# Image-prompt softmax taken relative to its last token: narrower score tables, difference columns and a fixed zero column

A Trainium2 kernel in raw Bass, reviewed for correctness before it was run.

## The reference

~~~python
import numpy as np
import jax
import jax.numpy as jnp
def _softmax(x, axis=-1):
    return jax.nn.softmax(x, axis=axis)
def _gelu(x):
    return jax.nn.gelu(x, approximate=True)
def _silu(x):
    return jax.nn.silu(x)
def _sigmoid(x):
    return jax.nn.sigmoid(x)
def _layernorm(x, axis=-1, eps=1e-05):
    m = jnp.mean(x, axis=axis, keepdims=True)
    v = jnp.var(x, axis=axis, keepdims=True)
    return (x - m) / jnp.sqrt(v + eps)
def _scatter_add(tgt, idx, src, axis=0):
    return tgt.at[idx].add(src)
def _segment_sum(src, seg, n):
    return jax.ops.segment_sum(src, seg, n)
kernel_name = 'mk_xattn_seq_d1_seqx_r4_8824ba'
def setup_inputs(seed: int=0):
    np.random.seed(seed)
    _w = jnp.asarray
    def _rec_inputs():
        import jax
        import jax.numpy as jnp
        _rk = jax.random.key(seed)
        x = -0.000719 + 1.001 * jax.random.normal(jax.random.fold_in(_rk, 1), (8, 512, 320), jnp.float32)
        _lenS = 512 - jax.random.randint(jax.random.fold_in(_rk, 7), (8,), 0, max(1, 512 // 4) + 1, jnp.int32)
        _lenS2 = 64 - jax.random.randint(jax.random.fold_in(_rk, 8), (8,), 0, max(1, 64 // 4) + 1, jnp.int32)
        _ctx_2048P = jax.random.normal(jax.random.fold_in(_rk, 11), (8, 16, 512), jnp.float32)
        _ctx_2048c = jax.random.dirichlet(jax.random.fold_in(_rk, 511), 0.3 * jnp.ones((16,), jnp.float32), (8, 64))
        _ctx_2048t = jnp.einsum('bsk,bkd->bsd', _ctx_2048c, _ctx_2048P)
        _ctx_2048t = _ctx_2048t * jax.lax.rsqrt(jnp.mean(jnp.square(_ctx_2048t)) + 1e-12) * 0.953939
        ctx_2048 = 0.00257118 + 0.99863 * (_ctx_2048t + 0.3 * jax.random.normal(jax.random.fold_in(_rk, 611), (8, 64, 512), jnp.float32))
        fside_S_0 = jax.random.uniform(jax.random.fold_in(_rk, 12), (512,), jnp.float32, 0.0, 0.999706)
        return (x, ctx_2048, fside_S_0)
    x, ctx_2048, fside_S_0 = _rec_inputs()
    def _L0_xattn_setup():
        import jax, jax.numpy as jnp
        import numpy as np
        HEADS = 20
        NUM_TOKENS = 4
        IP_SCALE = 1.0
        SEM_SCALE = 0.5
        RESCALE = 1.0
        EPS = 1e-12
        def _l2norm(x, axis=-1):
            n = jnp.sqrt(jnp.sum(x * x, axis=axis, keepdims=True))
            return x / jnp.maximum(n, EPS)
        key = jax.random.key(seed)
        ks = jax.random.split(key, 10)
        B, S, C = (2, 256, 320)
        T, E = (81, 512)
        inp = {'hidden_states': jax.random.normal(ks[0], (B, S, C), jnp.float32), 'encoder_hidden_states': jax.random.normal(ks[1], (B, T, E), jnp.float32), 'spatial_mask': jax.random.uniform(ks[2], (S,), jnp.float32), 'W_q': jax.random.normal(ks[3], (C, C), jnp.float32) * C ** (-0.5), 'W_k': jax.random.normal(ks[4], (E, C), jnp.float32) * E ** (-0.5), 'W_v': jax.random.normal(ks[5], (E, C), jnp.float32) * E ** (-0.5), 'W_k_ip': jax.random.normal(ks[6], (E, C), jnp.float32) * E ** (-0.5), 'W_v_ip': jax.random.normal(ks[7], (E, C), jnp.float32) * E ** (-0.5), 'W_out': jax.random.normal(ks[8], (C, C), jnp.float32) * C ** (-0.5), 'b_out': jnp.zeros((C,), jnp.float32)}
        return inp
    _L0_xattn_all = _L0_xattn_setup()
    _L0_xattn_in = {k: v for k, v in _L0_xattn_all.items() if k in ('W_q', 'W_k', 'W_v', 'W_k_ip', 'W_v_ip', 'W_out', 'b_out')}
    del _L0_xattn_all
    return {'x': x, 'ctx_2048': ctx_2048, 'fside_S_0': fside_S_0, 'L0_xattn_W_q': _L0_xattn_in['W_q'], 'L0_xattn_W_k': _L0_xattn_in['W_k'], 'L0_xattn_W_v': _L0_xattn_in['W_v'], 'L0_xattn_W_k_ip': _L0_xattn_in['W_k_ip'], 'L0_xattn_W_v_ip': _L0_xattn_in['W_v_ip'], 'L0_xattn_W_out': _L0_xattn_in['W_out'], 'L0_xattn_b_out': _L0_xattn_in['b_out']}
def reference(x, ctx_2048, fside_S_0, L0_xattn_W_q, L0_xattn_W_k, L0_xattn_W_v, L0_xattn_W_k_ip, L0_xattn_W_v_ip, L0_xattn_W_out, L0_xattn_b_out):
    import jax
    import jax.numpy as jnp
    def _L0_xattn_ref(hidden_states, encoder_hidden_states, spatial_mask, W_q, W_k, W_v, W_k_ip, W_v_ip, W_out, b_out):
        import jax, jax.numpy as jnp
        import numpy as np
        HEADS = 20
        NUM_TOKENS = 4
        IP_SCALE = 1.0
        SEM_SCALE = 0.5
        RESCALE = 1.0
        EPS = 1e-12
        def _l2norm(x, axis=-1):
            n = jnp.sqrt(jnp.sum(x * x, axis=axis, keepdims=True))
            return x / jnp.maximum(n, EPS)
        B, S, C = hidden_states.shape
        H = HEADS
        Dh = C // H
        attn_scale = Dh ** (-0.5)
        residual = hidden_states
        text_ehs = encoder_hidden_states[:, :-NUM_TOKENS]
        ip_ehs = encoder_hidden_states[:, -NUM_TOKENS:]
        def heads(x):
            return x.reshape(B, -1, H, Dh).transpose(0, 2, 1, 3)
        q = heads(hidden_states @ W_q)
        k_t = heads(text_ehs @ W_k)
        v_t = heads(text_ehs @ W_v)
        scores_t = jnp.einsum('bhsd,bhtd->bhst', q, k_t) * attn_scale
        probs_t = jax.nn.softmax(scores_t, axis=-1)
        text_out = jnp.einsum('bhst,bhtd->bhsd', probs_t, v_t)
        text_out = text_out.transpose(0, 2, 1, 3).reshape(B, S, C)
        k_ip = heads(ip_ehs @ W_k_ip)
        v_ip = heads(ip_ehs @ W_v_ip)
        attn_scores = jnp.einsum('bhsd,bhnd->bhsn', q, k_ip) * attn_scale
        qsem = jnp.einsum('bhst,bte->bhse', probs_t, text_ehs)
        qsem = _l2norm(qsem)
        ip_n = _l2norm(ip_ehs)
        sem = jnp.einsum('bhse,bne->bhsn', qsem, ip_n)
        sem = jax.lax.stop_gradient(sem)
        fused = attn_scores + SEM_SCALE * sem
        probs_ip = jax.nn.softmax(fused, axis=-1)
        probs_ip = probs_ip * spatial_mask[None, None, :, None]
        ip_out = jnp.einsum('bhsn,bhnd->bhsd', probs_ip, v_ip)
        ip_out = ip_out.transpose(0, 2, 1, 3).reshape(B, S, C)
        out = text_out + IP_SCALE * ip_out
        out = out @ W_out + b_out
        out = out + residual
        return out / RESCALE
    x = _L0_xattn_ref(x, ctx_2048, fside_S_0, L0_xattn_W_q, L0_xattn_W_k, L0_xattn_W_v, L0_xattn_W_k_ip, L0_xattn_W_v_ip, L0_xattn_W_out, L0_xattn_b_out)
    return x
_drawn_inputs = setup_inputs
def setup_inputs(seed=0):
    import zlib
    import numpy as np
    out = dict(_drawn_inputs(seed))
    spreads = {'L0_xattn_b_out': (0.0, 0.1)}
    factors = {}
    for name, (base, spread) in spreads.items():
        noise = np.random.default_rng([zlib.crc32(name.encode()), seed]).standard_normal(out[name].shape)
        drawn = base * np.exp(spread * noise) if base else spread * noise
        out[name] = jnp.asarray(drawn.astype(out[name].dtype))
    for name, factor in factors.items():
        out[name] = (out[name] * factor).astype(out[name].dtype)
    return out
~~~

## The kernel before

This version passed the check below.

Parts that the change does not touch are left out, as marked.

~~~python
import math
from contextlib import ExitStack
import concourse.bass as bass
from concourse import mybir
F32 = mybir.dt.float32
F32R = mybir.dt.float32r
ALU = mybir.AluOpType
ACT = mybir.ActivationFunctionType
AX_X = mybir.AxisListType.X
P = 128
HEADS = 20
NIP = 4
SEM_SCALE = 0.5
EPS = 1e-12
GROUP = 4
DMA = 16
def xattn_kernel(nc, x, ctx_tokens, ip_mask, w_q, w_k, w_v, w_k_ip, w_v_ip, w_out, b_out, out):
    B, S, C = x.shape
    _, TOK, E = ctx_tokens.shape
    T = TOK - NIP
    D = C // HEADS
    SCALE = D ** -0.5
    TILES = S // P
    HALVES = TILES // 2
    HALF = 2 * P
    GROUPS = HEADS // GROUP
    UNITS = TILES * GROUPS
    GROWS = GROUP * D
    EC = E // P
    QC = -(-C // P)
    QROWS = [min(P, C - P * m) for m in range(QC)]
    PAIRS = B // 2
    TABW = TOK + D + 1
    FINW = NIP + D + 1
    ALL_UNITS, ALL_TILES, ALL_HALVES = B * UNITS, B * TILES, B * HALVES
    XRING, YRING, SRING, ARING = 5, TILES, TILES, TILES
    ERING, TRING = 5, 4
    SLEAD, LEAD, TLEAD = 4, 3, 2
    HPC = P // D
    NDIF = NIP - 1
    IPCOLS = HEADS * NDIF
    MASK_COL, ONE_COL = C + IPCOLS, C + IPCOLS + QC
    OUT_ROWS = ONE_COL + 1 - 2 * P
    KM_STEPS, GV_STEPS = GROUPS, 6
    SINGLE = ALL_TILES - TILES
    POST = [(t, 2) for t in range(0, SINGLE, 2)] + [(t, 1) for t in range(SINGLE, ALL_TILES)]
    assert TOK * 2 == P and C == 2 * P + 64 and GROWS * 2 == P and B == 8 and TILES == 4
    assert ONE_COL + 1 == QC * P
    es = ExitStack()
    with es:
        def sb(name, shape, dt=F32):
            return es.enter_context(nc.sbuf_tensor(name, shape, dt))
        def pb(name, shape):
            return es.enter_context(nc.psum_tensor(name, shape, F32))
        def sem(name):
            return es.enter_context(nc.semaphore(name))
# ... lines 57 to 60 left out
        place_used = {}
        def again(place, *shape):
            start = place_used.get(place.name, 0)
            place_used[place.name] = start + math.prod(shape)
# ... lines 65 to 103 left out
        ctx_lo = sb("ctx_lo", [P, EC, B * TOK], F32R)
        tab = sb("tab", [P, 2, HEADS, TABW])
        xh = sb("xh", [P, QC, HALF], F32R)
        xl = sb("xl", [P, QC - 1, HALF], F32R)
        qs = sb("qs", [P, 2, GROUPS, HALF], F32R)
        q_full = sb("q_full", [P, QC - 1, HALF])
        q_rest = sb("q_rest", [P, HALF])
        negmax = sb("negmax", [P, ERING, GROUP])
        e_sb = sb("e_sb", [P, ERING, GROUP * TOK])
        eT = again(place_w, TRING, 2 * P)
        junk = again(place_ctxT, 2, GROUP, TOK)
        quad = sb("quad", [P, TILES, HEADS])
        sip = sb("sip", [P, SRING, HEADS, NIP])
        fin = sb("fin", [P, TILES, HEADS, FINW])
        guard = again(place_ctxT, TILES, HEADS)
        quadc = again(place_ctxT, TILES, HEADS)
        rsum = again(place_ctxT, TILES, HEADS)
        lnq = again(place_ctxT, TILES, HEADS)
        rnorm = again(place_ctxT, TILES, HEADS)
        semn = again(place_wq, TILES, HEADS, NIP)
        fused = again(place_wq, TILES, HEADS, NIP)
        ipmax = again(place_ctxT, TILES, HEADS)
        ipd = again(place_wq, TILES, HEADS, NIP)
        ipe = again(place_ctxT, TILES, HEADS, NIP)
        ipsum = again(place_ctxT, TILES, HEADS)
        iprec = again(place_ctxT, TILES, HEADS)
        ipw = sb("ipw", [P, TILES, HEADS])
        mixed = sb("mixed", [P, ARING, QC * P])
        attnT = sb("attnT", [P, QC * P], F32R)
        attnT_low = sb("attnT_low", [P, QC * P], F32R)
        y_sb = again(place_w, YRING, C)
        sc_ps = pb("sc_ps", [P, 2, 512])
# ... lines 136 to 138 left out
        BANKS = [sc_ps[:, 0, :], sc_ps[:, 1, :], et_ps[:, 0, :], et_ps[:, 1, :], gv_ps[:, 0, :], gv_ps[:, 1, :]]
# ... lines 140 to 151 left out
        k_hi, k_lo, v_copied, g_copied, vip_made = (
            sem("k_hi"), sem("k_lo"), sem("v_copied"), sem("g_copied"), sem("vip_made"))
        wo_hi_made, wo_lo_made, u_lo_made = sem("wo_hi_made"), sem("wo_lo_made"), sem("u_lo_made")
        u_hi_made = sem("u_hi_made")
        ctx_hi_made, ctx_lo_made = sem("ctx_hi_made"), sem("ctx_lo_made")
        wv_hi_made, wv_lo_made, wk_hi_made, wk_lo_made = sem("wv_hi_made"), sem("wv_lo_made"), sem("wk_hi_made"), sem("wk_lo_made")
        u_copied, wq_hi_made, wq_lo_made = sem("u_copied"), sem("wq_hi_made"), sem("wq_lo_made")
        wq_pair_made = sem("wq_pair_made")
        u_shared, u_placed = sem("u_shared"), [sem(f"u_placed{b}") for b in range(B)]
        xT_done, xT_hi, xT_lo = sem("xT_done"), sem("xT_hi"), sem("xT_lo")
        q_done, q_hi, q_lo = sem("q_done"), sem("q_hi"), sem("q_lo")
        q_copied, q_part, q_split, q_rested = sem("q_copied"), sem("q_part"), sem("q_split"), sem("q_rested")
        ip_dif_made = sem("ip_dif_made")
        pool_turn = sem("pool_turn")
        km_made, tab_made = sem("km_made"), sem("tab_made")
        scores_done, max_done, exp_done = sem("scores_done"), sem("max_done"), sem("exp_done")
        eT_done, eT_copied = sem("eT_done"), sem("eT_copied")
        gv_done, quad_done, fin_copied = sem("gv_done"), sem("quad_done"), sem("fin_copied")
        guard_made, quadc_made, rsum_made = sem("guard_made"), sem("quadc_made"), sem("rsum_made")
        lnq_made = sem("lnq_made")
        rnorm_made, semn_made, fused_made = sem("rnorm_made"), sem("semn_made"), sem("fused_made")
        attn_made, ipmax_made, ipd_made, ipe_made = (
            sem("attn_made"), sem("ipmax_made"), sem("ipd_made"), sem("ipe_made"))
        ipsum_made, iprec_made, ipw_made, pip_made = (
            sem("ipsum_made"), sem("iprec_made"), sem("ipw_made"), sem("pip_made"))
# ... lines 177 to 179 left out
        LAST_ATTN, LAST_IP, LAST_OUT = BANKS[0], BANKS[1][:, 0:P], BANKS[2][:, 0:C]
# ... lines 181 to 200 left out
        HALF_UNITS = UNITS // HALVES
        MISC = {}
# ... lines 203 to 218 left out
        MISC_ORDER = [("x", 0, 0), ("x", 1, 0), ("q", 0, 0), ("q", 1, 0), ("q", 2, 0), ("v", 0, 0), ("x", 0, 1), ("x", 1, 1)]
# ... lines 220 to 230 left out
        K_BANKS, U_BANKS = (5, 4, 3), (3, 4, 5, 3, 4)
# ... lines 232 to 236 left out
        def _(sp):
# ... lines 238 to 243 left out
            sp.dma_start(wk, w_k.rearrange("(c p) n -> p c n", p=P)).then_inc(in_wk, DMA)
            sp.dma_start(wkip, w_k_ip.rearrange("(c p) n -> p c n", p=P)).then_inc(in_wkip, DMA)
            def load_square(nat, w, loaded, copies):
                sp.dma_start(nat[:, 0:QC - 1], w[0:2 * P, :].rearrange("(c p) n -> p c n", p=P)).then_inc(loaded, DMA)
# ... lines 248 to 263 left out
            place_u(0)
            sp.dma_start(u_nat[0:64], w_out[2 * P:C, :].unsqueeze(1).to_broadcast([64, B, C])).then_inc(u_shared, DMA)
            sp.dma_start(u_nat[127:128], b_out.rearrange("(a b c) -> a b c", a=1, b=1).to_broadcast([1, B, C])).then_inc(u_shared, DMA)
            for t in range(ALL_TILES):
                sp.wait_ge(y_made, t + 1)
# ... lines 269 to 277 left out
        def _(pool):
# ... lines 279 to 284 left out
            pool.wait_ge(consts_step, 2)
            g.affine_select(out=head_of_row[:], in_=head_of_row[:], compare_op=ALU.is_ge, fill=0.0, base=0,
                            pattern=[[-D, HPC]], channel_multiplier=1).then_inc(consts_step, 1)
            pool.wait_ge(consts_step, 3)
            g.affine_select(out=head_of_row[:], in_=head_of_row[:], compare_op=ALU.is_ge, fill=0.0, base=D - 1,
                            pattern=[[D, HPC]], channel_multiplier=-1).then_inc(consts_step, 1)
            pool.wait_ge(consts_step, 4)
            g.tensor_copy(group_mask[0:64], head_of_row[0:64, 0:GROUP]).then_inc(consts_made, 1)
            pool.wait_ge(consts_made, 1)
            g.tensor_copy(group_mask[64:P], head_of_row[64:P, GROUP:HPC]).then_inc(consts_made, 1)
            pool.wait_ge(consts_made, 2)
            g.memset(neg_half[:], -0.5).then_inc(consts_made, 1)
            g.memset(e_sb[:].rearrange("p r (h t) -> p (r h) t", t=TOK)[:, :, T:TOK], 0.0).then_inc(zeros_made, 1)
            pool.wait_ge(consts_made, 3)
            pool.wait_ge(ip_step, 2)
            g.tensor_tensor(ip_rn[:], ip_ssc[:], neg_half[0:B * NIP, 0:1], ALU.pow).then_inc(ip_rn_made, 1)
            pool.wait_ge(zeros_made, 2)
            pool.wait_ge(ip_rn_made, 1)
            for par in range(2):
                for r in range(2):
                    g.memset(tab[64 * r:64 * r + T, par, r::2, TABW - 1:TABW], 1.0).then_inc(zeros_made, 1)
                    pool.wait_ge(zeros_made, 3 + 2 * par + r)
            def km_step(b, c):
                g.tensor_tensor(
                    km[:, b % 2, c].rearrange("p s (j t) -> p s j t", t=TOK),
                    ktok[:, :, c, TOK * b:TOK * b + TOK].unsqueeze(2).to_broadcast([P, 2, GROUP, TOK]),
                    group_mask[:].unsqueeze(1).unsqueeze(3).to_broadcast([P, 2, GROUP, TOK]),
                    ALU.mult).then_inc(km_made, 1)
            def tab_step(b, n):
                r, pair = n % 2, b // 2
                src = 64 * (b % 2)
                rows = slice(64 * r, 64 * r + T)
                if n < 4:
                    h0 = 10 * (n // 2) + r
                    g.tensor_copy(tab[rows, b % 2, h0:h0 + 9:2, 0:TOK],
                                  g_sb[src:src + T, pair, :].unsqueeze(1).to_broadcast([T, 5, TOK])).then_inc(tab_made, 1)
                else:
                    v = v_sb[src:src + T, pair, :].rearrange("p (h d) -> p h d", d=D)
                    g.tensor_copy(tab[rows, b % 2, r::2, TOK:TOK + D], v[:, r::2, :]).then_inc(tab_made, 1)
                pool.wait_ge(tab_made, GV_STEPS * b + n + 1)
                pool.sem_inc(pool_turn, 1)
            pool.wait_ge(wq_hi_made, 1)
            g.tensor_copy(wq_pair[:, :, 0:64], wq_hi[:, :, 2 * P:C]).then_inc(wq_pair_made, 1)
            pool.wait_ge(wq_lo_made, 1)
            g.tensor_copy(wq_pair[:, :, 64:P], wq_lo[:, :, 2 * P:C]).then_inc(wq_pair_made, 1)
            pool.wait_ge(zeros_made, 6)
            pool.wait_ge(g_copied, 2)
            for n in range(GV_STEPS):
                if n == 4:
                    pool.wait_ge(v_copied, 1)
                tab_step(0, n)
# ... lines 336 to 339 left out
            pool.wait_ge(in_mask, DMA)
            g.tensor_copy(mixed[:, :, MASK_COL:ONE_COL], mask_sb[:].unsqueeze(2).to_broadcast([P, ARING, QC])).then_inc(consts_made, 1)
            g.memset(mixed[:, :, ONE_COL:ONE_COL + 1], 1.0).then_inc(consts_made, 1)
            def builds(t, part):
                b, s = divmod(t, TILES)
# ... lines 345 to 354 left out
                if k == 5:
                    pool.wait_ge(fused_made, t // 2)
                    pool.sem_inc(pool_turn, 1)
                if k == 6:
# ... lines 359 to 365 left out
            def split_q(half, m):
                pool.wait_ge(*q_copied_at(m, half))
                done = 4 * (QC - 1) * (half - 1) + 4 * m
                for a in range(2):
                    own, other = slice(64 * a, 64 * a + 64), slice(64 - 64 * a, P - 64 * a)
                    c = 2 * m + a
                    g.tensor_copy(qs[own, half % 2, c, :], q_full[own, m, :]).then_inc(q_part, 1)
                    pool.wait_ge(q_part, done + 2 * a + 1)
                    g.tensor_tensor(qs[other, half % 2, c, :], q_full[own, m, :], qs[own, half % 2, c, :].bitcast(F32),
                                    ALU.subtract).then_inc(q_part, 1)
                    pool.wait_ge(q_part, done + 2 * a + 2)
                pool.sem_inc(q_split, 1)
            def normalize(g):
                n, tiles = POST[g][1], ring(g)
                pool.wait_ge(rsum_made, g + 1)
                nc.gpsimd.tensor_tensor(
                    mixed[:, tiles, 0:C].rearrange("p t (h d) -> p t h d", d=D), fin[:, tiles, :, NIP:NIP + D],
                    rsum[:, tiles].unsqueeze(3).to_broadcast([P, n, HEADS, D]), ALU.mult).then_inc(attn_made, 1)
            def fuse(g):
                n, tiles = POST[g][1], ring(g)
                pool.wait_ge(rnorm_made, g + 1)
                nc.gpsimd.tensor_tensor(semn[:, tiles], fin[:, tiles, :, 0:NIP],
                                        rnorm[:, tiles].unsqueeze(3).to_broadcast([P, n, HEADS, NIP]), ALU.mult).then_inc(semn_made, 1)
                pool.wait_ge(semn_made, g + 1)
                nc.gpsimd.tensor_tensor(fused[:, tiles], semn[:, tiles], sip[:, tiles], ALU.add).then_inc(fused_made, 1)
            def centre(g):
                n, tiles = POST[g][1], ring(g)
                pool.wait_ge(ipmax_made, g + 1)
                nc.gpsimd.tensor_tensor(ipd[:, tiles], fused[:, tiles], ipmax[:, tiles].unsqueeze(3).to_broadcast([P, n, HEADS, NIP]),
                                        ALU.subtract).then_inc(ipd_made, 1)
            def weigh(g):
                (t, n), tiles = POST[g], ring(g)
                pool.wait_ge(iprec_made, g + 1)
                pool.sem_inc(pool_turn, 1)
                nc.gpsimd.tensor_tensor(ipw[:, tiles], iprec[:, tiles],
                                        mask_sb[:, t % TILES:t % TILES + n].unsqueeze(2).to_broadcast([P, n, HEADS]),
                                        ALU.mult).then_inc(ipw_made, 1)
                pool.wait_ge(ipw_made, g + 1)
                nc.gpsimd.tensor_tensor(
                    mixed[:, tiles, C:C + IPCOLS].rearrange("p t (h n) -> p t h n", n=NDIF), ipe[:, tiles, :, 0:NDIF],
                    ipw[:, tiles].unsqueeze(3).to_broadcast([P, n, HEADS, NDIF]), ALU.mult).then_inc(pip_made, 1)
            def half(h):
                before = h > 0
# ... lines 409 to 431 left out
        def _(act):
            nc.scalar.preload_act_table_set("natural_log_exp_and_others")
            def x_hi(half, n):
                act.wait_ge(xT_done, 2 * half + n + 1)
                ps = mi_ps[:, misc_bank(("x", n, half)), :]
                if n == 0:
                    nc.scalar.copy(xh[:, 0:2, :], ps.rearrange("p (c t) -> p c t", c=2)).then_inc(xT_hi, 1)
                else:
                    nc.scalar.copy(xh[0:64, 2, :], ps[64:P, 0:HALF]).then_inc(xT_hi, 1)
            def copy_q(half, m):
                act.wait_ge(q_done, QC * half + m + 1)
                if half > 1:
                    act.wait_ge(*q_split_at(m, half - 1))
                nc.scalar.copy(q_full[:, m, :], mi_ps[:, misc_bank(("q", m, half)), 0:HALF]).then_inc(q_copied, 1)
            def q_high(half, m):
                act.wait_ge(q_done, QC * half + m + 1)
# ... lines 448 to 450 left out
                last.then_inc(q_hi, 1)
            def exps(u):
                slot, bank = u % ERING, u % 2
                act.wait_ge(max_done, u + 1)
                for j in range(GROUP):
                    last = nc.scalar.activation(e_sb[:, slot, TOK * j:TOK * j + T], sc_ps[:, bank, TOK * j:TOK * j + T],
                                                ACT.Exp, bias=negmax[:, slot, j:j + 1])
                last.then_inc(exp_done, 1)
            def copy_fin(u):
                t, c = divmod(u, GROUPS)
                act.wait_ge(quad_done, u + 1)
                ps = gv_ps[:, u % 2, 0:GROUP * TABW].rearrange("p (h w) -> p h w", w=TABW)
                nc.scalar.copy(fin[:, t % TILES, GROUP * c:GROUP * c + GROUP, :], ps[:, :, TOK - NIP:TABW]).then_inc(fin_copied, 1)
            def copy_eT(u):
                act.wait_ge(eT_done, u + 1)
                nc.scalar.copy(eT[:, u % TRING, :], et_ps[:, u % 2, 0:2 * P]).then_inc(eT_copied, 1)
            for q in range(PAIRS):
                if q % 2 == 0:
                    act.wait_ge(pre_ctxT, q + 1)
                    nc.scalar.copy(ctxT[:, :, P * q:P * q + P],
                                   BANKS[q].rearrange("p (c t) -> p c t", c=EC)).then_inc(ctxT_act, 1)
                else:
                    act.wait_ge(ctxT_dve, q // 2 + 1)
                nc.scalar.copy(ctxM[:, :, P * q:P * q + P].rearrange("p c (b t) -> p c b t", t=TOK)[:, :, :, 0:T],
                               BANKS[q].rearrange("p (c b t) -> p c b t", b=2, t=TOK)[:, :, :, 0:T]).then_inc(ctxM_text, 1)
            x_hi(0, 0)
            x_hi(0, 1)
            act.wait_ge(ctxT_act, 2)
            act.wait_ge(ctxT_dve, 2)
            nc.scalar.copy(ctx_hi, ctxT).then_inc(ctx_hi_made, 1)
            act.wait_ge(in_wv, DMA)
            nc.scalar.copy(wv_hi, wv).then_inc(wv_hi_made, 1)
            act.wait_ge(in_wk, DMA)
            nc.scalar.copy(wk_hi, wk).then_inc(wk_hi_made, 1)
            act.wait_ge(in_wq, 3 * DMA)
            nc.scalar.copy(wq_hi[:], wq_nat).then_inc(wq_hi_made, 1)
            act.wait_ge(in_wo, 2 * DMA)
            nc.scalar.copy(wo_parts[:, 0], wo[:, 0:2]).then_inc(wo_hi_made, 1)
            for q in range(PAIRS - 1):
                act.wait_ge(pre_v, q + 1)
                nc.scalar.copy(v_sb[:, q, :], BANKS[q][:, 0:C]).then_inc(v_copied, 1)
            for m in range(QC):
                act.wait_ge(pre_k, m + 1)
                for a in range(QROWS[m] // 64):
                    for half in range(2):
                        nc.scalar.activation(ktok[64 * half:64 * half + 64, 0, 2 * m + a, :],
                                             BANKS[K_BANKS[m]][64 * a:64 * a + 64, :], ACT.Copy, scale=SCALE).then_inc(k_hi, 1)
                if m > 0:
                    q_high(0, m - 1)
# ... lines 500 to 502 left out
            act.wait_ge(pre_v, PAIRS)
            nc.scalar.copy(v_sb[:, PAIRS - 1, :], mi_ps[:, 1, 0:C]).then_inc(v_copied, 1)
            x_hi(1, 0)
            x_hi(1, 1)
            copy_eT(0)
            for n in range(5):
                rows = 96 + B * (n % 2 == 0)
                act.wait_ge(pre_u, n + 1)
                nc.scalar.copy(u_sb[0:rows, n], BANKS[U_BANKS[n]][0:rows, 0:C]).then_inc(u_copied, 1)
            exps(2)
            copy_eT(1)
            def slot(u):
# ... lines 515 to 524 left out
                if kind == "at":
                    act.wait_ge(attnT_done, index + 1)
                    nc.scalar.copy(attnT[:], mi_ps[:, misc_bank(("at", 0, index)), 0:QC * P]).then_inc(attnT_hi, 1)
                if norm is not None:
                    act.wait_ge(quadc_made, norm + 1)
# ... lines 530 to 532 left out
                if norm is not None:
                    act.wait_ge(lnq_made, norm + 1)
                    nc.scalar.activation(rnorm[:, ring(norm)], lnq[:, ring(norm)], ACT.Exp, scale=-0.5).then_inc(rnorm_made, 1)
                if u + TLEAD < ALL_UNITS:
                    copy_eT(u + TLEAD)
# ... lines 538 to 541 left out
                if b is not None:
                    act.wait_ge(u_shared, 2 * DMA)
                    act.wait_ge(u_placed[b], 6 * DMA)
                    nc.scalar.copy(u_all[0:OUT_ROWS, b, 0], u_nat[0:OUT_ROWS, b]).then_inc(u_hi_made, 1)
            for u in range(ALL_UNITS + GROUPS + 1):
                slot(u)
            act.wait_ge(last_done, 1)
            nc.scalar.copy(last_attnT[:, 0:2 * P], LAST_ATTN[:, 0:2 * P]).then_inc(last_hi, 1)
            act.wait_ge(last_done, 2)
            nc.scalar.copy(last_attnT[:, 2 * P:3 * P], LAST_IP).then_inc(last_hi, 1)
        @block.vector
        def _(dve):
            v = nc.vector
            v.memset(tab[:], 0.0).then_inc(zeros_made, 1)
            def x_low(half, n):
                dve.wait_ge(xT_hi, 2 * half + n + 1)
                ps = mi_ps[:, misc_bank(("x", n, half)), :]
                if n == 0:
                    v.tensor_tensor(xl[:], ps.rearrange("p (c t) -> p c t", c=2), xh[:, 0:2, :].bitcast(F32),
                                    ALU.subtract).then_inc(xT_lo, 1)
                else:
                    v.tensor_tensor(xh[64:P, 2, :], ps[64:P, 0:HALF], xh[0:64, 2, :].bitcast(F32),
                                    ALU.subtract).then_inc(xT_lo, 1)
            def q_low(half, m):
                dve.wait_ge(q_hi, q_lo_at(m, half)[1])
                ps = mi_ps[:, misc_bank(("q", m, half)), :]
                if m < QC - 1:
# ... lines 569 to 571 left out
                                               qs[0:64, half % 2, c, :].bitcast(F32), ALU.subtract)
                else:
                    c = GROUPS - 1
                    v.tensor_tensor(q_rest[64:P], ps[0:64, 0:HALF], qs[0:64, half % 2, c, :].bitcast(F32),
                                    ALU.subtract).then_inc(q_rested, 1)
                    dve.wait_ge(q_rested, half + 1)
                    last = v.tensor_tensor(qs[64:P, half % 2, c, :], ps[64:P, 0:HALF], q_rest[64:P], ALU.add)
                last.then_inc(q_lo, 1)
            def maxima(u):
                t, c = divmod(u, GROUPS)
                dve.wait_ge(scores_done, u + 1)
                ps = sc_ps[:, u % 2, 0:GROUP * TOK].rearrange("p (h t) -> p h t", t=TOK)
                v.tensor_copy(sip[:, t % SRING, GROUP * c:GROUP * c + GROUP, :], ps[:, :, T:TOK])
                v.tensor_reduce(negmax[:, u % ERING, :], ps[:, :, 0:T], AX_X, ALU.max, negate=True).then_inc(max_done, 1)
            def quadratic(u):
                t, c = divmod(u, GROUPS)
                dve.wait_ge(gv_done, u + 1)
                for j in range(GROUP):
                    h = GROUP * c + j
                    last = v.tensor_tensor_reduce(
                        out=junk[:, u % 2, j, 0:T], in0=gv_ps[:, u % 2, TABW * j:TABW * j + T],
                        in1=e_sb[:, u % ERING, TOK * j:TOK * j + T], scale=1.0, scalar=0.0,
                        op0=ALU.mult, op1=ALU.add, accum_out=quad[:, t % TILES, h:h + 1])
                last.then_inc(quad_done, 1)
            dve.wait_ge(in_ip, DMA)
            v.tensor_tensor_reduce(out=ip_sq[:], in0=ip_nat[:], in1=ip_nat[:], scale=1.0, scalar=0.0,
                                   op0=ALU.mult, op1=ALU.add, accum_out=ip_ss[:]).then_inc(ip_step, 1)
            dve.wait_ge(ip_step, 1)
            v.tensor_scalar(ip_ssc[:], ip_ss[:], EPS * EPS, None, ALU.max).then_inc(ip_step, 1)
            for q in (1, 3):
                dve.wait_ge(pre_ctxT, q + 1)
                v.tensor_copy(ctxT[:, :, P * q:P * q + P], BANKS[q].rearrange("p (c t) -> p c t", c=EC)).then_inc(ctxT_dve, 1)
                if q == 1:
                    dve.wait_ge(ip_rn_made, 1)
                    v.tensor_scalar(ipn[:], ip_nat[:], ip_rn[:], SEM_SCALE, ALU.mult, ALU.mult).then_inc(ipn_made, 1)
            dve.wait_ge(pre_ipn, 1)
            v.tensor_copy(ctxM.rearrange("p c (b t) -> p (c b) t", t=TOK)[:, :, T:TOK],
                          BANKS[5][:, 0:EC * B * NIP].rearrange("p (c n) -> p c n", n=NIP)).then_inc(ctxM_made, 1)
            x_low(0, 0)
            x_low(0, 1)
            dve.wait_ge(ctx_hi_made, 1)
            v.tensor_tensor(ctx_lo[:], ctxT, ctx_hi.bitcast(F32), ALU.subtract).then_inc(ctx_lo_made, 1)
            dve.wait_ge(wv_hi_made, 1)
            v.tensor_tensor(wv_lo, wv, wv_hi.bitcast(F32), ALU.subtract).then_inc(wv_lo_made, 1)
            dve.wait_ge(wk_hi_made, 1)
            v.tensor_tensor(wk_lo, wk, wk_hi.bitcast(F32), ALU.subtract).then_inc(wk_lo_made, 1)
            dve.wait_ge(wq_hi_made, 1)
            v.tensor_tensor(wq_lo[:], wq_nat, wq_hi[:].bitcast(F32), ALU.subtract).then_inc(wq_lo_made, 1)
            dve.wait_ge(pre_g, 1)
            for r in range(2):
                v.tensor_copy(g_sb[64 * r:64 * r + 64],
# ... lines 623 to 625 left out
            v.tensor_tensor(ip_dif[:, :, :, 0:NDIF], by_batch[:, :, :, T:T + NDIF],
                            by_batch[:, :, :, TOK - 1:TOK].to_broadcast([P, EC, B, NDIF]), ALU.subtract)
            v.tensor_copy(ip_dif[:, :, :, NDIF:NIP], by_batch[:, :, :, TOK - 1:TOK]).then_inc(ip_dif_made, 1)
            dve.wait_ge(wo_hi_made, 1)
            v.tensor_tensor(wo_parts[:, 1], wo[:, 0:2], wo_parts[:, 0].bitcast(F32), ALU.subtract).then_inc(wo_lo_made, 1)
            for m in range(QC):
                for a in range(QROWS[m] // 64):
                    for half in range(2):
                        c = 2 * m + a
                        dve.wait_ge(k_hi, 2 * c + 2)
                        v.scalar_tensor_tensor(out=ktok[64 * half:64 * half + 64, 1, c, :],
                                               in0=BANKS[K_BANKS[m]][64 * a:64 * a + 64, :], scalar=SCALE,
                                               in1=ktok[64 * half:64 * half + 64, 0, c, :].bitcast(F32),
                                               op0=ALU.mult, op1=ALU.subtract).then_inc(k_lo, 1)
                if m == 1:
                    q_low(0, 0)
# ... lines 642 to 644 left out
            q_low(0, 2)
            dve.wait_ge(pre_vip, 1)
            for m in range(QC):
                hp = QROWS[m] // D
# ... lines 649 to 651 left out
                v.tensor_tensor(
                    vip_bd[0:rows, m, B:B + B * hp * NDIF].rearrange("p (b h n) -> p b h n", h=hp, n=NDIF),
                    vip[:, :, 0:NDIF].unsqueeze(2).to_broadcast([rows, B, hp, NDIF]),
                    head_of_row[0:rows, 0:hp].unsqueeze(1).unsqueeze(3).to_broadcast([rows, B, hp, NDIF]),
                    ALU.mult).then_inc(vip_made, 1)
            x_low(1, 0)
            x_low(1, 1)
            maxima(2)
            def attnT_lows(t):
                dve.wait_ge(attnT_hi, t + 1)
                v.tensor_tensor(attnT_low[:], mi_ps[:, misc_bank(("at", 0, t)), 0:QC * P], attnT[:].bitcast(F32),
                                ALU.subtract).then_inc(attnT_lo, 1)
            def add_residual(product, t):
                dve.wait_ge(out_done, t + 1)
                if t >= YRING:
                    dve.wait_ge(y_stored[t % YRING], DMA * (t // YRING))
                v.tensor_tensor(y_sb[:, t % YRING], product, x_nat[:, t // 2 % XRING, t % 2], ALU.add).then_inc(y_made, 1)
            def slot(u):
                ended, top, spread, whole = (post_at(u, after) for after in (2, 4, 6, 7))
                if u + LEAD < ALL_UNITS:
                    maxima(u + LEAD)
                if spread is not None:
                    dve.wait_ge(ipe_made, spread + 1)
                    v.tensor_reduce(ipsum[:, ring(spread)], ipe[:, ring(spread)], AX_X, ALU.add).then_inc(ipsum_made, 1)
                if ended is not None:
                    t, n = POST[ended]
                    dve.wait_ge(fin_copied, GROUPS * (t + n))
                    ssum = fin[:, ring(ended), :, FINW - 1]
                    v.scalar_tensor_tensor(out=guard[:, ring(ended)], in0=ssum, scalar=EPS * EPS, in1=ssum,
                                           op0=ALU.mult, op1=ALU.mult).then_inc(guard_made, 1)
                if whole is not None:
                    dve.wait_ge(ipsum_made, whole + 1)
                    v.reciprocal(iprec[:, ring(whole)], ipsum[:, ring(whole)]).then_inc(iprec_made, 1)
                if ended is not None:
                    dve.wait_ge(guard_made, ended + 1)
                    v.tensor_tensor(quadc[:, ring(ended)], quad[:, ring(ended)], guard[:, ring(ended)], ALU.max).then_inc(quadc_made, 1)
                    v.reciprocal(rsum[:, ring(ended)], ssum).then_inc(rsum_made, 1)
# ... lines 689 to 696 left out
                if top is not None:
                    dve.wait_ge(fused_made, top + 1)
                    v.tensor_reduce(ipmax[:, ring(top)], fused[:, ring(top)], AX_X, ALU.max).then_inc(ipmax_made, 1)
                if kind == "x" and m == 0:
# ... lines 701 to 721 left out
        def _(pe):
# ... lines 723 to 777 left out
            def table_products(u):
                c, b = u % GROUPS, u // UNITS
                pe.wait_ge(eT_copied, u + 1)
                if u >= 2:
                    pe.wait_ge(fin_copied, u - 1)
                if u % UNITS == 0:
                    pe.wait_ge(tab_made, GV_STEPS * (b + 1))
                for r in range(2):
                    h = GROUP * c + 2 * r
# ... lines 787 to 823 left out
            def last_products():
# ... lines 825 to 828 left out
                pe.wait_ge(pip_made, len(POST))
                tr(LAST_IP, mixed[:, (ALL_TILES - 1) % ARING, 2 * P:3 * P], ident[:]).then_inc(last_done, 1)
                pe.wait_ge(last_lo, 2)
                for k in range(len(steps) - 3, len(steps)):
# ... lines 833 to 845 left out
            x_transposes(0, 1)
            pe.wait_ge(ctxM_made, 1)
            for q in range(PAIRS):
                pe.wait_ge(ctxM_text, q + 1)
# ... lines 850 to 855 left out
                tokens = slice(P * q, P * q + P)
                steps = [(cc[:, c, tokens], ww[:, c, :]) for cc, ww in ((ctx_hi, wv_hi), (ctx_lo, wv_hi), (ctx_hi, wv_lo))
                         for c in range(EC)]
                for n, (cc, ww) in enumerate(steps):
                    if q == 0 and n == EC:
                        pe.wait_ge(ctx_lo_made, 1)
                    if q == 0 and n == 2 * EC:
                        pe.wait_ge(wv_lo_made, 1)
                    last = mm(bank[:, 0:C], cc, ww, start=n == 0, stop=n == len(steps) - 1)
                last.then_inc(pre_v, 1)
            for q in range(PAIRS - 1):
                v_product(q, BANKS[q])
            by_batch = ctxT.rearrange("p c (b t) -> p c b t", t=TOK)
            pe.wait_ge(wk_lo_made, 1)
            pe.wait_ge(in_wkip, DMA)
            text_hi, text_lo = (cc.rearrange("p c (b t) -> p c b t", t=TOK)[:, :, :, 0:T] for cc in (ctx_hi, ctx_lo[:]))
            for m in range(QC):
                if m == 1:
                    pe.wait_ge(g_copied, 2)
                if m == 2:
                    pe.wait_ge(v_copied, PAIRS - 1)
                ps = BANKS[K_BANKS[m]][0:QROWS[m], :].rearrange("p (b t) -> p b t", t=TOK)
                cols = slice(P * m, P * m + QROWS[m])
                steps = [(ww[:, c, cols], cc[:, c]) for ww, cc in ((wk_hi, text_hi), (wk_lo, text_hi), (wk_hi, text_lo))
                         for c in range(EC)]
                for n, (ww, cc) in enumerate(steps):
                    mm(ps[:, :, 0:T], ww, cc, start=n == 0, stop=n == len(steps) - 1)
                for c in range(EC):
                    last = mm(ps[:, :, T:TOK], wkip[:, c, P * m:P * m + QROWS[m]], by_batch[:, c, :, T:TOK],
                              start=c == 0, stop=c == EC - 1)
                last.then_inc(pre_k, 1)
                if m == 0:
                    pe.wait_ge(wq_lo_made, 1)
                if m == QC - 1:
                    pe.wait_ge(wq_pair_made, 2)
                q_project(0, m)
            scores(0)
            scores(1)
            pe.wait_ge(in_wvip, DMA)
            pe.wait_ge(k_lo, 4)
            pe.wait_ge(ip_dif_made, 1)
            for m in range(QC):
                for c in range(EC):
                    last = mm(BANKS[5][0:QROWS[m], 32 * m:32 * m + 32].rearrange("p (b n) -> p b n", n=NIP),
                              wvip[:, c, P * m:P * m + QROWS[m]], ip_dif[:, c], start=c == 0, stop=c == EC - 1)
            last.then_inc(pre_vip, 1)
            pe.wait_ge(q_lo, 2)
            v_product(PAIRS - 1, mi_ps[:, 1, :])
            x_transposes(1, 0)
            x_transposes(1, 1)
            pe.wait_ge(zeros_made, 6)
            e_transposes(0)
            pe.wait_ge(vip_made, QC)
# ... lines 909 to 956 left out
_INS = ["x", "ctx_2048", "fside_S_0", "L0_xattn_W_q", "L0_xattn_W_k", "L0_xattn_W_v",
        "L0_xattn_W_k_ip", "L0_xattn_W_v_ip", "L0_xattn_W_out", "L0_xattn_b_out"]
def kernel(**inputs):
# ... lines 960 to 964 left out
    for name in _INS:
        a = _np.ascontiguousarray(inputs[name])
        arrays[f"in_{name}"] = a
        args.append(nc.dram_tensor(f"in_{name}", a.shape, mybir.dt.from_np(a.dtype), kind="ExternalInput").ap())
    out = nc.dram_tensor("out", inputs["x"].shape, F32, kind="ExternalOutput").ap()
# ... lines 970 to 974 left out
~~~

## The change

The softmax over the four image-prompt tokens does not change when one token's logit is subtracted from all four. The change therefore carries only three difference columns through `ctxM`, `tab`, `fin`, `sip` and `semn`, and keeps the fourth logit as a constant zero in `fused`. The PSUM table narrows from 81 to 80 columns per head, and the GpSimd `fuse` step handles three columns instead of four. The image keys now use the already built `ip_dif`, so its semaphore wait moves ahead of the K products.

~~~diff
--- before.py
+++ after.py
@@ -29,16 +29,16 @@
     EC = E // P
     QC = -(-C // P)
     QROWS = [min(P, C - P * m) for m in range(QC)]
     PAIRS = B // 2
-    TABW = TOK + D + 1
-    FINW = NIP + D + 1
+    NDIF = NIP - 1
+    TABW = T + NDIF + D + 1
+    FINW = NDIF + D + 1
     ALL_UNITS, ALL_TILES, ALL_HALVES = B * UNITS, B * TILES, B * HALVES
     XRING, YRING, SRING, ARING = 5, TILES, TILES, TILES
     ERING, TRING = 5, 4
     SLEAD, LEAD, TLEAD = 4, 3, 2
     HPC = P // D
-    NDIF = NIP - 1
     IPCOLS = HEADS * NDIF
     MASK_COL, ONE_COL = C + IPCOLS, C + IPCOLS + QC
     OUT_ROWS = ONE_COL + 1 - 2 * P
     KM_STEPS, GV_STEPS = GROUPS, 6
@@ -112,16 +112,16 @@
         e_sb = sb("e_sb", [P, ERING, GROUP * TOK])
         eT = again(place_w, TRING, 2 * P)
         junk = again(place_ctxT, 2, GROUP, TOK)
         quad = sb("quad", [P, TILES, HEADS])
-        sip = sb("sip", [P, SRING, HEADS, NIP])
+        sip = sb("sip", [P, SRING, HEADS, NDIF])
         fin = sb("fin", [P, TILES, HEADS, FINW])
         guard = again(place_ctxT, TILES, HEADS)
         quadc = again(place_ctxT, TILES, HEADS)
         rsum = again(place_ctxT, TILES, HEADS)
         lnq = again(place_ctxT, TILES, HEADS)
         rnorm = again(place_ctxT, TILES, HEADS)
-        semn = again(place_wq, TILES, HEADS, NIP)
+        semn = again(place_wq, TILES, HEADS, NDIF)
         fused = again(place_wq, TILES, HEADS, NIP)
         ipmax = again(place_ctxT, TILES, HEADS)
         ipd = again(place_wq, TILES, HEADS, NIP)
         ipe = again(place_ctxT, TILES, HEADS, NIP)
@@ -160,9 +160,9 @@
         u_shared, u_placed = sem("u_shared"), [sem(f"u_placed{b}") for b in range(B)]
         xT_done, xT_hi, xT_lo = sem("xT_done"), sem("xT_hi"), sem("xT_lo")
         q_done, q_hi, q_lo = sem("q_done"), sem("q_hi"), sem("q_lo")
         q_copied, q_part, q_split, q_rested = sem("q_copied"), sem("q_part"), sem("q_split"), sem("q_rested")
-        ip_dif_made = sem("ip_dif_made")
+        ip_dif_made, ip_last_made = sem("ip_dif_made"), sem("ip_last_made")
         pool_turn = sem("pool_turn")
         km_made, tab_made = sem("km_made"), sem("tab_made")
         scores_done, max_done, exp_done = sem("scores_done"), sem("max_done"), sem("exp_done")
         eT_done, eT_copied = sem("eT_done"), sem("eT_copied")
@@ -293,10 +293,11 @@
             pool.wait_ge(consts_made, 1)
             g.tensor_copy(group_mask[64:P], head_of_row[64:P, GROUP:HPC]).then_inc(consts_made, 1)
             pool.wait_ge(consts_made, 2)
             g.memset(neg_half[:], -0.5).then_inc(consts_made, 1)
+            g.memset(fused[:, :, :, NDIF:NIP], 0.0).then_inc(consts_made, 1)
             g.memset(e_sb[:].rearrange("p r (h t) -> p (r h) t", t=TOK)[:, :, T:TOK], 0.0).then_inc(zeros_made, 1)
-            pool.wait_ge(consts_made, 3)
+            pool.wait_ge(consts_made, 4)
             pool.wait_ge(ip_step, 2)
             g.tensor_tensor(ip_rn[:], ip_ssc[:], neg_half[0:B * NIP, 0:1], ALU.pow).then_inc(ip_rn_made, 1)
             pool.wait_ge(zeros_made, 2)
             pool.wait_ge(ip_rn_made, 1)
@@ -315,13 +316,13 @@
                 src = 64 * (b % 2)
                 rows = slice(64 * r, 64 * r + T)
                 if n < 4:
                     h0 = 10 * (n // 2) + r
-                    g.tensor_copy(tab[rows, b % 2, h0:h0 + 9:2, 0:TOK],
-                                  g_sb[src:src + T, pair, :].unsqueeze(1).to_broadcast([T, 5, TOK])).then_inc(tab_made, 1)
+                    g.tensor_copy(tab[rows, b % 2, h0:h0 + 9:2, 0:T + NDIF],
+                                  g_sb[src:src + T, pair, 0:T + NDIF].unsqueeze(1).to_broadcast([T, 5, T + NDIF])).then_inc(tab_made, 1)
                 else:
                     v = v_sb[src:src + T, pair, :].rearrange("p (h d) -> p h d", d=D)
-                    g.tensor_copy(tab[rows, b % 2, r::2, TOK:TOK + D], v[:, r::2, :]).then_inc(tab_made, 1)
+                    g.tensor_copy(tab[rows, b % 2, r::2, T + NDIF:T + NDIF + D], v[:, r::2, :]).then_inc(tab_made, 1)
                 pool.wait_ge(tab_made, GV_STEPS * b + n + 1)
                 pool.sem_inc(pool_turn, 1)
             pool.wait_ge(wq_hi_made, 1)
             g.tensor_copy(wq_pair[:, :, 0:64], wq_hi[:, :, 2 * P:C]).then_inc(wq_pair_made, 1)
@@ -378,17 +379,17 @@
             def normalize(g):
                 n, tiles = POST[g][1], ring(g)
                 pool.wait_ge(rsum_made, g + 1)
                 nc.gpsimd.tensor_tensor(
-                    mixed[:, tiles, 0:C].rearrange("p t (h d) -> p t h d", d=D), fin[:, tiles, :, NIP:NIP + D],
+                    mixed[:, tiles, 0:C].rearrange("p t (h d) -> p t h d", d=D), fin[:, tiles, :, NDIF:NDIF + D],
                     rsum[:, tiles].unsqueeze(3).to_broadcast([P, n, HEADS, D]), ALU.mult).then_inc(attn_made, 1)
             def fuse(g):
                 n, tiles = POST[g][1], ring(g)
                 pool.wait_ge(rnorm_made, g + 1)
-                nc.gpsimd.tensor_tensor(semn[:, tiles], fin[:, tiles, :, 0:NIP],
-                                        rnorm[:, tiles].unsqueeze(3).to_broadcast([P, n, HEADS, NIP]), ALU.mult).then_inc(semn_made, 1)
+                nc.gpsimd.tensor_tensor(semn[:, tiles], fin[:, tiles, :, 0:NDIF],
+                                        rnorm[:, tiles].unsqueeze(3).to_broadcast([P, n, HEADS, NDIF]), ALU.mult).then_inc(semn_made, 1)
                 pool.wait_ge(semn_made, g + 1)
-                nc.gpsimd.tensor_tensor(fused[:, tiles], semn[:, tiles], sip[:, tiles], ALU.add).then_inc(fused_made, 1)
+                nc.gpsimd.tensor_tensor(fused[:, tiles, :, 0:NDIF], semn[:, tiles], sip[:, tiles], ALU.add).then_inc(fused_made, 1)
             def centre(g):
                 n, tiles = POST[g][1], ring(g)
                 pool.wait_ge(ipmax_made, g + 1)
                 nc.gpsimd.tensor_tensor(ipd[:, tiles], fused[:, tiles], ipmax[:, tiles].unsqueeze(3).to_broadcast([P, n, HEADS, NIP]),
@@ -459,9 +460,9 @@
             def copy_fin(u):
                 t, c = divmod(u, GROUPS)
                 act.wait_ge(quad_done, u + 1)
                 ps = gv_ps[:, u % 2, 0:GROUP * TABW].rearrange("p (h w) -> p h w", w=TABW)
-                nc.scalar.copy(fin[:, t % TILES, GROUP * c:GROUP * c + GROUP, :], ps[:, :, TOK - NIP:TABW]).then_inc(fin_copied, 1)
+                nc.scalar.copy(fin[:, t % TILES, GROUP * c:GROUP * c + GROUP, :], ps[:, :, T:TABW]).then_inc(fin_copied, 1)
             def copy_eT(u):
                 act.wait_ge(eT_done, u + 1)
                 nc.scalar.copy(eT[:, u % TRING, :], et_ps[:, u % 2, 0:2 * P]).then_inc(eT_copied, 1)
             for q in range(PAIRS):
@@ -580,9 +581,9 @@
             def maxima(u):
                 t, c = divmod(u, GROUPS)
                 dve.wait_ge(scores_done, u + 1)
                 ps = sc_ps[:, u % 2, 0:GROUP * TOK].rearrange("p (h t) -> p h t", t=TOK)
-                v.tensor_copy(sip[:, t % SRING, GROUP * c:GROUP * c + GROUP, :], ps[:, :, T:TOK])
+                v.tensor_copy(sip[:, t % SRING, GROUP * c:GROUP * c + GROUP, :], ps[:, :, T:T + NDIF])
                 v.tensor_reduce(negmax[:, u % ERING, :], ps[:, :, 0:T], AX_X, ALU.max, negate=True).then_inc(max_done, 1)
             def quadratic(u):
                 t, c = divmod(u, GROUPS)
                 dve.wait_ge(gv_done, u + 1)
@@ -604,10 +605,14 @@
                 if q == 1:
                     dve.wait_ge(ip_rn_made, 1)
                     v.tensor_scalar(ipn[:], ip_nat[:], ip_rn[:], SEM_SCALE, ALU.mult, ALU.mult).then_inc(ipn_made, 1)
             dve.wait_ge(pre_ipn, 1)
-            v.tensor_copy(ctxM.rearrange("p c (b t) -> p (c b) t", t=TOK)[:, :, T:TOK],
-                          BANKS[5][:, 0:EC * B * NIP].rearrange("p (c n) -> p c n", n=NIP)).then_inc(ctxM_made, 1)
+            ip_cols = ctxM.rearrange("p c (b t) -> p (c b) t", t=TOK)
+            ip_ps = BANKS[5][:, 0:EC * B * NIP].rearrange("p (c n) -> p c n", n=NIP)
+            v.tensor_copy(ip_cols[:, :, TOK - 1:TOK], ip_ps[:, :, NDIF:NIP]).then_inc(ip_last_made, 1)
+            dve.wait_ge(ip_last_made, 1)
+            v.tensor_tensor(ip_cols[:, :, T:TOK - 1], ip_ps[:, :, 0:NDIF],
+                            ip_cols[:, :, TOK - 1:TOK].to_broadcast([P, EC * B, NDIF]), ALU.subtract).then_inc(ctxM_made, 1)
             x_low(0, 0)
             x_low(0, 1)
             dve.wait_ge(ctx_hi_made, 1)
             v.tensor_tensor(ctx_lo[:], ctxT, ctx_hi.bitcast(F32), ALU.subtract).then_inc(ctx_lo_made, 1)
@@ -864,10 +869,10 @@
                     last = mm(bank[:, 0:C], cc, ww, start=n == 0, stop=n == len(steps) - 1)
                 last.then_inc(pre_v, 1)
             for q in range(PAIRS - 1):
                 v_product(q, BANKS[q])
-            by_batch = ctxT.rearrange("p c (b t) -> p c b t", t=TOK)
             pe.wait_ge(wk_lo_made, 1)
+            pe.wait_ge(ip_dif_made, 1)
             pe.wait_ge(in_wkip, DMA)
             text_hi, text_lo = (cc.rearrange("p c (b t) -> p c b t", t=TOK)[:, :, :, 0:T] for cc in (ctx_hi, ctx_lo[:]))
             for m in range(QC):
                 if m == 1:
@@ -880,9 +885,9 @@
                          for c in range(EC)]
                 for n, (ww, cc) in enumerate(steps):
                     mm(ps[:, :, 0:T], ww, cc, start=n == 0, stop=n == len(steps) - 1)
                 for c in range(EC):
-                    last = mm(ps[:, :, T:TOK], wkip[:, c, P * m:P * m + QROWS[m]], by_batch[:, c, :, T:TOK],
+                    last = mm(ps[:, :, T:TOK], wkip[:, c, P * m:P * m + QROWS[m]], ip_dif[:, c],
                               start=c == 0, stop=c == EC - 1)
                 last.then_inc(pre_k, 1)
                 if m == 0:
                     pe.wait_ge(wq_lo_made, 1)
@@ -892,9 +897,8 @@
             scores(0)
             scores(1)
             pe.wait_ge(in_wvip, DMA)
             pe.wait_ge(k_lo, 4)
-            pe.wait_ge(ip_dif_made, 1)
             for m in range(QC):
                 for c in range(EC):
                     last = mm(BANKS[5][0:QROWS[m], 32 * m:32 * m + 32].rearrange("p (b n) -> p b n", n=NIP),
                               wvip[:, c, P * m:P * m + QROWS[m]], ip_dif[:, c], start=c == 0, stop=c == EC - 1)
~~~

## The check

The check is the build for the chip, then a run in the instruction-level simulator with its race detector on. The run must end, and the outputs must be finite and agree with the reference within bounds. The ways it can end:

A. it passes
B. a data race: two accesses to the same memory (SBUF, PSUM or DRAM) that nothing orders, a PSUM bank conflict among them
C. a semaphore race: a wait that different increments can meet, or an increment or clear that is not ordered with a wait and can change what the wait sees
D. deadlock or hang: instructions wait on each other for ever, whether the build finds the cycle, the simulator stops, or the run times out
E. NaN or inf turns up in an output or on the way
F. wrong values: finite, but they differ from the reference by more than the check allows
G. a read of memory that was never written or still holds another tile's data, or an access out of bounds
H. the build refuses the kernel: no space, an operand or instruction that the hardware rules do not allow, or a check of the builder such as low-precision accumulation
I. the chip stops the program with an error

## The review, before the run

**Least trusted place: the constant zero column of `fused`.** It is now written once, near the start of the Pool program: `g.memset(fused[:, :, :, NDIF:NIP], 0.0).then_inc(consts_made, 1)`. `fused` is not a buffer of its own. It is `again(place_wq, TILES, HEADS, NIP)`, a second use of `place_wq`.

The allocation of `place_wq` is not shown, but the sizes identify it. Before the change, `semn`, `fused` and `ipd` took 3 × 4·20·4 = 960 words per partition. That is exactly `QC * C` = 3·320, the size of the natural-layout W_q. `wq_nat` is also used without `[:]`, like the other views into places, while `wq_hi[:]` and `wq_lo[:]` are tensors.

After the change `semn` takes 240 words, so `fused` covers words 240 to 559 and the memset hits words 243, 247, … 559. In `wq_nat` these are columns 243 to 319 of chunk 0 and columns 3 to 239 of chunk 1.

**What orders that memset against the W_q load?** SP fills `wq_nat` by DMA and raises `in_wq` to `3 * DMA`. The Pool program shown waits only on `consts_step`, `consts_made` and `ip_step` around the memset, never on `in_wq`. Nothing in the old kernel would make SP wait for Pool before this load, since Pool first touched this place in `fuse`. Two writers of the same bytes are therefore unordered.

Neither order would be right. If the DMA lands last, the zeros become W_q values and the fourth logit is wrong. If the memset lands last, it can zero weights before `nc.scalar.copy(wq_hi[:], wq_nat)` and the DVE subtraction read them. The old code was safe because each `fuse` rewrote all four columns of its tiles of `fused`, long after `wq_lo_made`. The race detector should report the overlap early, before any output is compared.

**`consts_made` counts.** Pool's own wait is raised from 3 to 4. The total becomes 6 with the mask copy and the ones column. A hidden wait for 5 on the constants of `mixed` would now be one short and could be met before the last write. That is a second, later suspicion.

**Deadlock.** PE now waits for `ip_dif_made` before the K products. DVE produces it after `pre_g` and the weight splits. ACT's `wq_hi` needs the input loads, the context copies and, through `x_hi(0, 0)` and `x_hi(0, 1)`, PE's first x transposes. None of these needs a K product, so there is no cycle in the code shown. `ip_last_made` is raised once and waited on once by DVE, directly after the producer.

**Widths.** `TABW` = 60+3+16+1 = 80, and four heads use 320 of the 512 words in a bank. `copy_fin` reads `T:TABW`, 20 columns, which equals `FINW` = 3+16+1. The values sit at `T + NDIF` in `tab` and at `NDIF` in `fin`, and the ones column stays at `TABW - 1`. `quadratic` still reads columns 0 to T. These agree. `place_wq` now uses 880 of 960 words, so it fits.

**Difference algebra.** `ctxM` holds scaled normalised differences, and `ip_dif` gives key differences in columns 0 to 2. Both parts of the logit are relative to token 3, whose logit is 0. `ipmax`, `centre` and the exponentials use all four columns, and `negmax` uses text columns only. Softmax is unchanged.

**New DVE subtraction.** One operand is in PSUM and the other is a broadcast SBUF column written before a semaphore wait. The output columns `T:TOK - 1` are disjoint from the column it reads. PE reads `ctxM` after `ctxM_made`. The dtype of `ctxM` is not shown, so a small build risk remains.

**Other reads.** Column 3 of the K scores is still produced but no longer copied to `sip`. The last column of `g_sb` is no longer copied to `tab`. Neither leaves an unwritten read.

Chances: A 5%, B 82%, C 3%, D 1%, E 1%, F 5%, G 1%, H 2%, I 0%.

Forecast: B

## The result

The version failed with a data race.

~~~text
RaceCondition: Single-core race (core 0)
WRITE(place_wq) without proper synchronization with prior op WRITE(place_wq) which is Pool instruction #14, but this WRITE is only synchronized with Pool instructions through #4. The current op is SDMA packets on HWDGE queue of SP (qSPDynamicHW) engines 0,1,2,3,4,5,6,7,8,9,10,11,12,13,14,15 (#9 on engine 0).
Prior Instruction I-220 :  PL Memset out=[dt.float32@place_wq_set+243:[[960, 128], [4, 80]]] mode=Const constant=0  update:S[consts_made]++1
Current Instruction I-61 :  SP DMACopy out=[dt.float32@place_wq_set:[[960, 128], [320, 2], [1, 320]]] in=[dt.float32@in_L0_xattn_W_q_set:[[320, 128], [40960, 2], [1, 320]]] queue=qSPDynamicHW mode=Copy oob_is_err=True cce_op=AluOpType.bypass single_packet=False ant_dge_precooked=True  update:S[in_wq]+=16
~~~

## The repair

A later version passed the same check. Against the failing version:

~~~diff
--- before.py
+++ after.py
@@ -288,21 +288,20 @@
             pool.wait_ge(consts_step, 3)
             g.affine_select(out=head_of_row[:], in_=head_of_row[:], compare_op=ALU.is_ge, fill=0.0, base=D - 1,
                             pattern=[[D, HPC]], channel_multiplier=-1).then_inc(consts_step, 1)
             pool.wait_ge(consts_step, 4)
             g.tensor_copy(group_mask[0:64], head_of_row[0:64, 0:GROUP]).then_inc(consts_made, 1)
             pool.wait_ge(consts_made, 1)
             g.tensor_copy(group_mask[64:P], head_of_row[64:P, GROUP:HPC]).then_inc(consts_made, 1)
             pool.wait_ge(consts_made, 2)
             g.memset(neg_half[:], -0.5).then_inc(consts_made, 1)
-            g.memset(fused[:, :, :, NDIF:NIP], 0.0).then_inc(consts_made, 1)
             g.memset(e_sb[:].rearrange("p r (h t) -> p (r h) t", t=TOK)[:, :, T:TOK], 0.0).then_inc(zeros_made, 1)
-            pool.wait_ge(consts_made, 4)
+            pool.wait_ge(consts_made, 3)
             pool.wait_ge(ip_step, 2)
             g.tensor_tensor(ip_rn[:], ip_ssc[:], neg_half[0:B * NIP, 0:1], ALU.pow).then_inc(ip_rn_made, 1)
             pool.wait_ge(zeros_made, 2)
             pool.wait_ge(ip_rn_made, 1)
             for par in range(2):
                 for r in range(2):
                     g.memset(tab[64 * r:64 * r + T, par, r::2, TABW - 1:TABW], 1.0).then_inc(zeros_made, 1)
                     pool.wait_ge(zeros_made, 3 + 2 * par + r)
             def km_step(b, c):
@@ -322,18 +321,19 @@
                 else:
                     v = v_sb[src:src + T, pair, :].rearrange("p (h d) -> p h d", d=D)
                     g.tensor_copy(tab[rows, b % 2, r::2, T + NDIF:T + NDIF + D], v[:, r::2, :]).then_inc(tab_made, 1)
                 pool.wait_ge(tab_made, GV_STEPS * b + n + 1)
                 pool.sem_inc(pool_turn, 1)
             pool.wait_ge(wq_hi_made, 1)
             g.tensor_copy(wq_pair[:, :, 0:64], wq_hi[:, :, 2 * P:C]).then_inc(wq_pair_made, 1)
             pool.wait_ge(wq_lo_made, 1)
             g.tensor_copy(wq_pair[:, :, 64:P], wq_lo[:, :, 2 * P:C]).then_inc(wq_pair_made, 1)
+            g.memset(fused[:, :, :, NDIF:NIP], 0.0).then_inc(consts_made, 1)
             pool.wait_ge(zeros_made, 6)
             pool.wait_ge(g_copied, 2)
             for n in range(GV_STEPS):
                 if n == 4:
                     pool.wait_ge(v_copied, 1)
                 tab_step(0, n)
             for c in range(GROUPS):
                 pool.wait_ge(k_hi, 2 * c + 2)
                 pool.wait_ge(k_lo, 2 * c + 2)
~~~

## Which parts matter

Each of these was run through the same check:

- only the part of the repair at lines 297 to 299 (from `g.memset(fused[:, :, :, NDIF:NIP], 0.0).then_inc(consts_made, 1)`) of the failing version: passed the check
- only the part of the repair at lines 331 to 331 (from `pool.wait_ge(zeros_made, 6)`) of the failing version: failed with a data race, as before

## Why

**The fault.** The failing version writes the constant fourth logit once, early in the Pool program:

`g.memset(fused[:, :, :, NDIF:NIP], 0.0).then_inc(consts_made, 1)`

`fused` has no memory of its own. It is `again(place_wq, TILES, HEADS, NIP)`, and the same place first holds W_q as loaded from DRAM.

**The addresses.** `semn` now takes 4·20·3 = 240 words, so `fused` starts at word 240. Its fourth column is words 243, 247, … 559. The tool prints the same pattern: `place_wq_set+243:[[960, 128], [4, 80]]`.

The DMA in the message writes `[[960, 128], [320, 2], [1, 320]]`, which is words 0 to 639 of every partition. All 80 zeroed words lie inside it.

**The order.** The Pool waits printed before the memset are on `consts_step` and `consts_made`. None of them concerns `in_wq`. In the other direction, the tool finds the load ordered after Pool only through #4, while the memset is Pool #14. In the simulated order the memset came first and the load's write to the same words came second. The detector stopped there.

The old kernel rewrote all four columns in each `fuse`, long after W_q had been split. Pool made no early write to this place in the lines shown. Turning a repeated full write into a one-time write moved the first use of the words as `fused` to a point that nothing orders after the load.

**The repair.** It takes the memset out of the early constants and puts it after this line and the copy that follows it:

`pool.wait_ge(wq_lo_made, 1)`

That wait closes the chain. ACT waits for `in_wq` at `3 * DMA` before it copies `wq_nat` to `wq_hi`. DVE waits for `wq_hi_made` before it reads `wq_nat` for `wq_lo`. When `wq_lo_made` is raised, the load and both printed readers of `wq_nat` have finished.

**What the runs of parts decide.**
- The removal at lines 297 to 299 passed on its own, so the early memset is the whole of the reported race.
- The later memset alone failed as before, because the early one was still there.

**Cure or silence.** The removal alone only silences the check. In the lines shown nothing then writes the fourth column of `fused`, since `fuse` writes `0:NDIF`. `ipmax` and `centre` still read all four columns, so the fourth logit would be words left from W_q. Those are finite, with a spread of about 320^-0.5 ≈ 0.056. A shift of that size moves a softmax weight by about 0.014 at most (p(1 − p) ≤ 1/4). The run evidently stayed within the bounds, but its error is not shown. The later memset makes the value a true zero, and the two parts together are the cure.

The change of `pool.wait_ge(consts_made, 4)` back to 3 is needed bookkeeping. At that point Pool has issued only three increments in the lines shown, and its later ones come after the wait. Keeping 4 would leave Pool waiting for itself (not run).

**Not settled.** The evidence does not show how large the output error is when the load lands over the zeros. It also does not show what happens when the memset lands after the load, or which line gives SP its ordering through Pool #4.

## On a chip

Yes, it could give wrong values with no error: zeros landing after the load could destroy W_q words before `wq_hi` or `wq_lo` is made, while zeros landing before it would be replaced by small W_q words as the fourth logit. This rests on the code and on the Trainium skill's architecture overview, by which engines run independently and only semaphores order them. No chip run is shown, and which order the chip would take is unknown.

## The review in hindsight

The review chose B and named the exact pair of writes. The deciding step was to ask where `fused` lives: it read `again(place_wq, TILES, HEADS, NIP)` and matched 960 words to `QC * C`. It then placed the memset at "words 243, 247, … 559" inside the first two chunks of W_q, and the tool printed the same pattern.

One sentence was stronger than its support: "Nothing in the old kernel would make SP wait for Pool before this load". The tool reports the load ordered after Pool through #4, so some ordering exists. It stops ten instructions short of the memset, so the conclusion stands.

The second suspicion, a wait on `consts_made` met one increment early, did not show up. The repaired kernel still has six increments, with the zero column's ahead of the two for `mixed`, and it passed.

## What to carry to other kernels

When a buffer that was rewritten on every trip becomes partly a constant written once, find the memory it shares and everyone who uses that memory earlier. Check that the one-time write comes after waits that cover every write and every read of the earlier contents, on every engine and queue, and that nothing writes those words again later; do not put it among the other constants at the start without that check. A pass after deleting a racing initialisation does not show that the value was unneeded: here the run passed although, in the code shown, nothing wrote the zero column any more.
